# A change to a kernel

A Trainium2 kernel in Tile. Each change is traced through the code before it is run; then its result is given, and at the end why.

## The reference

~~~python
import numpy as np
import jax
import jax.numpy as jnp
def _softmax(x, axis=-1):
    return jax.nn.softmax(x, axis=axis)
def _gelu(x):
    return jax.nn.gelu(x, approximate=True)
def _silu(x):
    return jax.nn.silu(x)
def _sigmoid(x):
    return jax.nn.sigmoid(x)
def _layernorm(x, axis=-1, eps=1e-5):
    m = jnp.mean(x, axis=axis, keepdims=True)
    v = jnp.var(x, axis=axis, keepdims=True)
    return (x - m) / jnp.sqrt(v + eps)
def _scatter_add(tgt, idx, src, axis=0):
    return tgt.at[idx].add(src)
def _segment_sum(src, seg, n):
    return jax.ops.segment_sum(src, seg, n)
kernel_name = 'mk_adj_resnorm_d2_adj_512_afa544'
def setup_inputs(seed: int = 0):
    np.random.seed(seed)
    _w = jnp.asarray
    def _rec_inputs():
        import jax
        import jax.numpy as jnp
        _gk = jax.random.key(seed)
        x = -0.0002928 + 1 * jax.random.normal(jax.random.fold_in(_gk, 1), (64, 256, 512), jnp.float32)
        _a = jax.random.bernoulli(jax.random.fold_in(_gk, 2), 0.125, (256, 256))
        _af = _a.astype(jnp.float32)
        adj = _af
        return x, adj
    x, adj = _rec_inputs()
    def _L0_gnn_setup():
        import jax, jax.numpy as jnp
        import numpy as np
        B, N, D, H = (4, 2048, 512, 8)
        HD = D // H
        key = jax.random.key(seed)
        ks = jax.random.split(key, 10)
        x = jax.random.normal(ks[0], (B, N, D), dtype=jnp.float32)
        adj = (jax.random.uniform(ks[1], (N, N)) < 0.1).astype(jnp.float32)
        s = 1.0 / np.sqrt(D)
        Wq = jax.random.normal(ks[2], (D, D), dtype=jnp.float32) * s
        Wk = jax.random.normal(ks[3], (D, D), dtype=jnp.float32) * s
        Wv = jax.random.normal(ks[4], (D, D), dtype=jnp.float32) * s
        Wo = jax.random.normal(ks[5], (D, D), dtype=jnp.float32) * s
        bq = jnp.zeros((D,), jnp.float32)
        bk = jnp.zeros((D,), jnp.float32)
        bv = jnp.zeros((D,), jnp.float32)
        bo = jnp.zeros((D,), jnp.float32)
        return {'x': x, 'adj': adj, 'Wq': Wq, 'bq': bq, 'Wk': Wk, 'bk': bk, 'Wv': Wv, 'bv': bv, 'Wo': Wo, 'bo': bo}
    _L0_gnn_all = _L0_gnn_setup()
    _L0_gnn_in = {k: v for k, v in _L0_gnn_all.items() if k in ('Wq', 'bq', 'Wk', 'bk', 'Wv', 'bv', 'Wo', 'bo', )}
    del _L0_gnn_all
    def _L1_gnn_setup():
        import jax, jax.numpy as jnp
        import numpy as np
        B, N, D, O = (8, 4096, 512, 512)
        key = jax.random.key(seed)
        k1, k2, k3, k4 = jax.random.split(key, 4)
        x = jax.random.normal(k1, (B, N, D), dtype=jnp.float32)
        adj = jax.random.uniform(k2, (N, N), dtype=jnp.float32)
        weight = jax.random.normal(k3, (D, O), dtype=jnp.float32) * 0.02
        bias = jax.random.normal(k4, (O,), dtype=jnp.float32) * 0.02
        return {'x': x, 'adj': adj, 'weight': weight, 'bias': bias}
    _L1_gnn_all = _L1_gnn_setup()
    _L1_gnn_in = {k: v for k, v in _L1_gnn_all.items() if k in ('weight', 'bias', )}
    del _L1_gnn_all
    return {
        "x": x,
        "adj": adj,
        "L0_gnn_Wq": _L0_gnn_in["Wq"],
        "L0_gnn_bq": _L0_gnn_in["bq"],
        "L0_gnn_Wk": _L0_gnn_in["Wk"],
        "L0_gnn_bk": _L0_gnn_in["bk"],
        "L0_gnn_Wv": _L0_gnn_in["Wv"],
        "L0_gnn_bv": _L0_gnn_in["bv"],
        "L0_gnn_Wo": _L0_gnn_in["Wo"],
        "L0_gnn_bo": _L0_gnn_in["bo"],
        "L1_gnn_weight": _L1_gnn_in["weight"],
        "L1_gnn_bias": _L1_gnn_in["bias"],
    }
def reference(x, adj, L0_gnn_Wq, L0_gnn_bq, L0_gnn_Wk, L0_gnn_bk, L0_gnn_Wv, L0_gnn_bv, L0_gnn_Wo, L0_gnn_bo, L1_gnn_weight, L1_gnn_bias):
    import jax
    import jax.numpy as jnp
    def _L0_gnn_ref(x, adj, Wq, bq, Wk, bk, Wv, bv, Wo, bo):
        import jax, jax.numpy as jnp
        import numpy as np
        B, N, D, H = (4, 2048, 512, 8)
        HD = D // H
        b, n, d = x.shape
        q = (x @ Wq + bq).reshape(b, n, H, HD)
        k = (x @ Wk + bk).reshape(b, n, H, HD)
        v = (x @ Wv + bv).reshape(b, n, H, HD)
        scores = jnp.einsum('bqhd,bkhd->bhqk', q, k) / jnp.sqrt(jnp.float32(HD))
        scores = scores + (1.0 - adj)[None, None, :, :] * -1000000000.0
        attn = jax.nn.softmax(scores, axis=-1)
        out = jnp.einsum('bhqk,bkhd->bqhd', attn, v).reshape(b, n, d)
        return out @ Wo + bo
    def _L1_gnn_ref(x, adj, weight, bias):
        import jax, jax.numpy as jnp
        import numpy as np
        B, N, D, O = (8, 4096, 512, 512)
        y = jnp.einsum('nm,bmd->bnd', adj, x)
        out = jnp.einsum('bnd,do->bno', y, weight) + bias
        return out
    x = _layernorm(x + _L0_gnn_ref(x, adj, L0_gnn_Wq, L0_gnn_bq, L0_gnn_Wk, L0_gnn_bk, L0_gnn_Wv, L0_gnn_bv, L0_gnn_Wo, L0_gnn_bo), axis=-1)
    x = _layernorm(x + _L1_gnn_ref(x, adj, L1_gnn_weight, L1_gnn_bias), axis=-1)
    return x
~~~

## The kernel

This version passes the check below.

~~~python
import math
from contextlib import ExitStack
import concourse.bass as bass
import concourse.tile as tile
from concourse import mybir
from concourse.masks import make_identity
F32 = mybir.dt.float32
F32R = mybir.dt.float32r
I32 = mybir.dt.int32
AF = mybir.ActivationFunctionType
OP = mybir.AluOpType
AX = mybir.AxisListType
P = 128
H = 8
EPS = 1e-5
FINE = 4096.0
RHO = 4095 / 4096
CUT = 4096 / 4095 * (1 - 2.0 ** -13)
MASKED = -1000000000.0
RANGE = 1e15
def tile_adj_resnorm(tc, x, adj, wq, bq, wk, bk, wv, bv, wo, bo, w1, b1, out):
    good = fast(tc, x, adj, wq, bq, wk, bk, wv, bv, wo, bo, w1, b1, out)
    with tc.If(good < P):
        general(tc, x, adj, wq, bq, wk, bk, wv, bv, wo, bo, w1, b1, out)
def fast(tc, x, adj, wq, bq, wk, bk, wv, bv, wo, bo, w1, b1, out):
    nc = tc.nc
    B, N, D = x.shape
    HD = D // H
    DC = D // P
    NC = N // P
    NP = B // 2
    HF = D // 2
    assert B % 2 == 0 and B > 4 and D == 512 and N == 256 and HD == 64
    qscale = 1.0 / math.sqrt(HD)
    xc = x.rearrange("(t b) (c p) d -> t b c p d", b=2, p=P)
    xb = x.rearrange("(t b) (m i) (d q j) -> t d q i (b m) j", b=2, i=32, d=DC, q=4)
    xr = x.rearrange("(t b) (c p) d -> t p b c d", b=2, p=P)
    outr = out.rearrange("(t b) (c p) d -> t b p c d", b=2, p=P)
    ctx = ExitStack()
    pool = lambda name, bufs, **kw: ctx.enter_context(tc.tile_pool(name=name, bufs=bufs, **kw))
    cpool = pool("consts", 1)
    one = pool("one", 1)
    two = pool("two", 2)
    four = pool("four", 4)
    wring = pool("wr", 6)
    scratch = pool("scratch", 1, space=bass.MemoryType.DRAM)
    small = pool("small", 2)
    ps_at = pool("ps_at", 5, space=bass.MemoryType.PSUM)
    ps_mm = pool("ps_mm", 3, space=bass.MemoryType.PSUM)
    XC, XF, XP, R, Q, K, V, E, SM, O, SET, HL, ST, LN = ({} for _ in range(14))
    RAW, SCRATCH, W = {}, {}, {}
    def load_x(p, i):
        if p < NP:
            t = XC[p, i] = four.tile([P, D], F32, name="x")
            for q in range(4):
                nc.sync.dma_start(t[q * 32:(q + 1) * 32].rearrange("i (m j) -> i m j", j=32), xb[p, i, q])
    def load_r(p):
        if p < NP:
            t = two.tile([P, 2, NC, D], F32, name="r")
            nc.sync.dma_start(t, xr[p])
            R[p] = [t[:, b] for b in range(2)]
    def by_partition(b, name):
        t = cpool.tile([P, DC], F32, name=name)
        nc.sync.dma_start(t, b.rearrange("(c p) -> p c", p=P))
        return t
    def on_all(b, name):
        t = cpool.tile([P, D], F32, name=name)
        nc.sync.dma_start(t, b.partition_broadcast(P))
        return t
    STAGES = [("v", 0), ("qk1", 0), ("qk0", 1)]
    for p in range(1, NP):
        STAGES += [("v", p), ("qk1", p), ("o", p - 1), *([("qk0", p + 1)] if p + 1 < NP else []), ("l", p - 1)]
    STAGES += [("o", NP - 1), ("l", NP - 1)]
    ended = [0]
    def ring(name):
        return [wring.tile([P, 2, 2, D], F32R, name="wr") for _ in range(3)]
    def load_w(stage):
        name, p = stage
        if stage not in W and not (p == NP - 1 and name in "ol"):
            W[stage] = ring(name)
            for i in range(3):
                nc.gpsimd.dma_start(W[stage][i], SCRATCH[name, i])
    def end_stage():
        ended[0] += 1
        if ended[0] + 1 < len(STAGES) and ended[0] > 1:
            load_w(STAGES[ended[0] + 1])
    def split(raw, parts):
        high, low, diff = parts
        nc.scalar.activation(high, raw, AF.Copy, scale=CUT)
        nc.vector.scalar_tensor_tensor(low, high.bitcast(F32), -RHO, raw, op0=OP.mult, op1=OP.add)
        nc.vector.scalar_tensor_tensor(diff, high.bitcast(F32), -1 / FINE, low.bitcast(F32), op0=OP.mult, op1=OP.add)
        nc.scalar.activation(low, low.bitcast(F32), AF.Copy, scale=FINE / RHO)
    def keep(name, i, k, part):
        if (name, i) not in SCRATCH:
            SCRATCH[name, i] = scratch.tile([P, 2, 2, D], F32, name=f"{name}{i}")
        to = SCRATCH[name, i] if k is None else SCRATCH[name, i][:, k // 2, k % 2]
        nc.sync.dma_start(to, part.bitcast(F32))
    def split_in_ring(stage, k):
        name, p = stage
        if k == 0:
            W[stage] = ring(name)
        t = [w[:, k // 2, k % 2] for w in W[stage]]
        if name == "v":
            split(RAW["v", k], t)
        else:
            g, which = int(name[2]), "qk"[k // 2]
            raw = RAW[which][:, 2 * (k % 2):2 * (k % 2) + 2, g * HF:(g + 1) * HF]
            split(raw, [u.rearrange("p (k e) -> p k e", k=2) for u in t])
        if k == DC - 1:
            for i in range(3):
                keep(name, i, None, W[stage][i])
    def split_aside(name, k):
        t = [four.tile([P, D], F32R, name="sh") for _ in range(3)]
        split(RAW[name, k], t)
        for i in range(3):
            keep(name, i, k, t[i])
    ones = cpool.tile([P, 32], F32, name="ones")
    nc.gpsimd.memset(ones, 1.0)
    rows0 = []
    for i in range(4):
        t = four.tile([P, D], F32, name="o")
        nc.sync.dma_start(t, xc[0, i // 2, i % 2])
        rows0.append(t)
    for which, w in (("q", wq), ("k", wk)):
        RAW[which] = two.tile([P, DC, D], F32, name="r")
        nc.scalar.dma_start(RAW[which][:, :, 0:HF], w.rearrange("(c p) e -> p c e", p=P)[:, :, 0:HF])
    ident = one.tile([P, P], F32, name="z")
    make_identity(nc, ident)
    nc.scalar.activation(small.tile([P, 1], F32, name="table"), ones[:, 0:1], AF.Exp)
    bq_s, bk_s = by_partition(bq, "bq"), by_partition(bk, "bk")
    for k in range(DC):
        RAW["v", k] = four.tile([P, D], F32, name="sh")
        nc.sync.dma_start(RAW["v", k], wv[k * P:(k + 1) * P])
    for which, w in (("q", wq), ("k", wk)):
        nc.scalar.dma_start(RAW[which][:, :, HF:], w.rearrange("(c p) e -> p c e", p=P)[:, :, HF:])
    adj_s = two.tile([P, NC, N], F32, name="vc")
    nc.sync.dma_start(adj_s, adj.rearrange("(c p) m -> p c m", p=P))
    for i in range(4):
        load_x(1, i)
    for k in range(DC):
        RAW["o", k] = four.tile([P, D], F32, name="sl")
        nc.sync.dma_start(RAW["o", k], wo[k // 2 * HF:(k // 2 + 1) * HF].rearrange("(h a i) e -> a h i e", h=4, a=2)[k % 2])
    bv_s = cpool.tile([P, DC], F32, name="bv")
    for d in range(DC):
        nc.sync.dma_start(bv_s[:, d:d + 1], bv.rearrange("(g h a i u) -> g a h i u", h=4, a=2, i=32, u=1)[d // 2, d % 2])
    bo_s, b1_s = on_all(bo, "bo"), on_all(b1, "b1")
    for k in range(DC):
        RAW["l", k] = four.tile([P, D], F32, name="sd")
        nc.sync.dma_start(RAW["l", k], w1[k * P:(k + 1) * P])
    power = cpool.tile([P, 2], F32, name="power")
    nc.gpsimd.memset(power, -0.5)
    adjT = cpool.tile([P, NC, N], F32R, name="adjT")
    mask = adjT.bitcast(F32)
    acc = cpool.tile([P, 2, N // 32], F32, name="acc")
    def adj_t():
        pt = ps_mm.tile([P, NC, N], F32, name="mm")
        for mc in range(NC):
            for c in range(NC):
                nc.tensor.transpose(pt[:, mc, c * P:(c + 1) * P], adj_s[:, c, mc * P:(mc + 1) * P], ident)
        nc.vector.tensor_copy(adjT, pt)
        square = two.tile([P, NC, N], F32, name="vc")
        nc.vector.tensor_tensor(square, adj_s, adj_s, op=OP.mult)
        nc.vector.tensor_tensor(square, square, adj_s, op=OP.not_equal)
        nc.vector.memset(acc, 0.0)
        nc.vector.tensor_reduce(acc[:, 0, 0:1], square, AX.XY, OP.max)
        nc.vector.tensor_scalar(acc, acc, RANGE * RANGE, None, op0=OP.mult)
    def bv_wo():
        wide = one.tile([P, DC, P], F32, name="z")
        nc.vector.tensor_copy(wide, bv_s[:, :, None].to_broadcast([P, DC, P]))
        pm = ps_mm.tile([P, D], F32, name="mm")
        for d in range(DC):
            nc.tensor.matmul(pm, wide[:, d, :], RAW["o", d], start=d == 0, stop=d == DC - 1)
        nc.vector.tensor_tensor(bo_s, bo_s, pm, op=OP.add)
    def x_first(i):
        if i == 0:
            for d in range(DC):
                if d % 2 == 0:
                    t = one.tile([P, 2, D], F32, name=f"e{2 + d // 2}")
                XF[0, d] = t[:, d % 2]
        pt = ps_mm.tile([P, DC, P], F32, name="mm")
        for d in range(DC):
            nc.tensor.transpose(pt[:, d, :], rows0[i][:, d * P:(d + 1) * P], ident)
        for d in range(DC):
            to = XF[0, d][:, i * P:(i + 1) * P]
            if d % 2:
                nc.scalar.activation(to, pt[:, d], AF.Copy)
            else:
                nc.vector.tensor_copy(to, pt[:, d])
    def x_t(p, k):
        if p < NP:
            XF[p, k] = two.tile([P, D], F32, name="xT")
            nc.vector.transpose(XF[p, k], XC.pop((p, k)))
            load_x(p + 1, k)
    def x_high(p, k):
        if p < NP:
            XP[p, k] = [four.tile([P, D], F32R, name=n) for n in ("high", "low", "diff")]
            nc.scalar.activation(XP[p, k][0], XF[p, k], AF.Copy, scale=CUT)
    def rest(parts, a):
        high, low, diff = parts
        nc.vector.scalar_tensor_tensor(low, high.bitcast(F32), -RHO, a, op0=OP.mult, op1=OP.add)
        nc.vector.scalar_tensor_tensor(diff, low.bitcast(F32), -FINE, high.bitcast(F32), op0=OP.mult, op1=OP.add)
    def x_rest(p, k):
        if p < NP:
            rest(XP[p, k], XF.pop((p, k)) if p else XF[p, k])
    def set_high(name, p, b, half, a):
        free = p == NP - 1 and (name, half) != ("o", 0) and (name, b) != ("l", 1)
        names = ("high", "low", "diff") if free else ("sh", "sl", "sd")
        t = SET[name, p, b, half] = [four.tile([P, 2, N], F32R, name=n) for n in names]
        nc.scalar.activation(t[0], a, AF.Copy, scale=CUT)
    def o_high(p, b, g):
        if 0 <= p < NP:
            set_high("o", p, b, g, O[p, b, g])
    def o_rest(p, b, g):
        if 0 <= p < NP:
            rest(SET["o", p, b, g], O.pop((p, b, g)))
    def operands(name, p, j, k):
        cols = slice(j * P, (j + 1) * P)
        if name == "v":
            pairs = [(XP[p, k][i][:, cols], W["v", p][i][:, k // 2, k % 2]) for i in range(3)]
        elif name in "qk":
            g, c = divmod(j, 2)
            if p == 0 and g == 0:
                return [(RAW[name][:, k, cols], XF[p, k])]
            e = slice(c * P, (c + 1) * P)
            w = [t[:, "qk".index(name)].rearrange("p s (k e) -> p (s k) e", k=2)[:, k, e] for t in W[f"qk{g}", p]]
            pairs = [(w[i], XP[p, k][i]) for i in range(3)]
        else:
            b, c = divmod(j, 2)
            t = SET[name, p, b, k // 2]
            pairs = [(t[i][:, k % 2, c * P:(c + 1) * P], W[name, min(p, NP - 2)][i][:, k // 2, k % 2]) for i in range(3)]
        return [pairs[i] for i in (1, 0, 2)]
    def product(name, p, j):
        pm = ps_mm.tile([P, D], F32, name="mm")
        pairs = [operands(name, p, j, k) for k in range(DC)]
        n = len(pairs[0])
        for i in range(n):
            for k in range(DC):
                nc.tensor.matmul(pm, *pairs[k][i], start=i == 0 and k == 0, stop=i == n - 1 and k == DC - 1)
        scale = RHO if n == 3 else 1.0
        b, c = divmod(j, 2)
        if name in "ol":
            r = R[p][b][:, c]
            if c == 0:
                ST[p, name, b] = two.tile([P, 2], F32, name="sums")
            nc.vector.scalar_tensor_tensor(r, pm, scale, r, op0=OP.mult, op1=OP.add, accum_out=ST[p, name, b][:, c:c + 1])
        elif name == "v":
            if c == 0:
                V[p, b] = two.tile([P, NC, D], F32, name="v")
            nc.scalar.activation(V[p, b][:, c], pm, AF.Copy, scale=scale)
        else:
            T, bias = (K, bk_s) if name == "k" else (Q, bq_s)
            if c == 0:
                T[p, b] = two.tile([P, 2, 2, N], F32, name=name + "T")
            nc.scalar.activation(T[p, b][:, c].rearrange("p b i -> p (b i)"), pm, AF.Identity, bias=bias[:, j:j + 1], scale=scale)
    def values(p, g, between=()):
        if not 0 <= p < NP:
            for f, *args in between:
                f(*args)
            return
        at = ps_at.tile([P, 2, N], F32, name="at")
        for b in range(2):
            sm = SM.pop((p, g, b))
            for h in range(4):
                nc.tensor.matmul(at[h * 32:(h + 1) * 32, b, :], ones, sm[:, h % 2, h // 2, :], start=True, stop=True)
        zc = one.tile([P, 2, N], F32, name="zc")
        nc.scalar.activation(zc, at, AF.Copy)
        for f, *args in between:
            f(*args)
        vc = []
        for b in range(2):
            at = ps_at.tile([P, 2, N], F32, name="at")
            for a in range(2):
                for kc in range(NC):
                    for h in range(4):
                        col = g * HF + h * HD + a * 32
                        nc.tensor.matmul(at[h * 32:(h + 1) * 32, a, :], V[p, b][:, kc, col:col + 32],
                                         E[p, g, b, kc][:, h % 2, h // 2, :], start=kc == 0, stop=kc == NC - 1)
            vc.append(two.tile([P, 2, N], F32, name="vc"))
            nc.scalar.activation(vc[b], at, AF.Copy)
        n = 2 * N // 32
        z = one.tile([P, 2 * N], F32, name="z")
        nc.vector.transpose(z, zc.rearrange("p b n -> p (b n)"))
        z1 = z.rearrange("p (j k) -> p j k", k=32)[:, :, 0]
        rz = small.tile([P, n], F32, name="rz")
        nc.vector.reciprocal(rz, z1)
        rs = one.tile([P, 2, N], F32, name="zc")
        nc.vector.transpose(rs.rearrange("p b n -> p (b n)"), rz[:, :, None].to_broadcast([P, n, 32]))
        seen = small.tile([P, n], F32, name="seen")
        nc.gpsimd.tensor_tensor(seen, rz, z1, op=OP.add)
        total = acc.rearrange("p b j -> p (b j)")
        nc.gpsimd.tensor_tensor(total, total, seen, op=OP.add)
        for b in range(2):
            O[p, b, g] = four.tile([P, 2, N], F32, name="o")
            nc.vector.tensor_tensor(O[p, b, g], vc[b], rs[:, b, None].to_broadcast([P, 2, N]), op=OP.mult)
    def scores(p, g):
        if not 0 <= p < NP:
            return
        for b in range(2):
            for kc in range(NC):
                sc = [ps_at.tile([P, 2, N], F32, name="at") for s in range(2)]
                for a in range(2):
                    for s in range(2):
                        r = slice(s * HD, (s + 1) * HD)
                        nc.tensor.matmul(sc[s][:, a, :], K[p, g][r, a, b, kc * P:(kc + 1) * P], Q[p, g][r, a, b, :],
                                         start=True, stop=True)
                e = E[p, g, b, kc] = one.tile([P, 2, 2, N], F32, name=f"e{2 * b + kc}")
                for s in range(2):
                    nc.scalar.activation(e[:, s], sc[s], AF.Exp, scale=qscale)
    def masked(p, g, b, kc):
        if 0 <= p < NP:
            e = E[p, g, b, kc].rearrange("p s a n -> p (s a) n")
            nc.vector.tensor_tensor(e, e, mask[:, kc:kc + 1, :].to_broadcast([P, 4, N]), op=OP.mult)
    def summed(p, g, b):
        if 0 <= p < NP:
            sm = SM[p, g, b] = two.tile([P, 2, 2, N], F32, name="sm")
            nc.vector.tensor_tensor(sm, E[p, g, b, 0], E[p, g, b, 1], op=OP.add)
    def masks(p, g, b):
        return [(masked, p, g, b, 0), (masked, p, g, b, 1), (summed, p, g, b)]
    def biased(p, b, bias):
        if 0 <= p < NP:
            nc.vector.tensor_tensor(R[p][b], R[p][b], bias[:, None, :].to_broadcast([P, NC, D]), op=OP.add)
    def with_bo(p, b):
        biased(p, b, bo_s)
    def with_b1(p, b):
        biased(p, b, b1_s)
    def mean(p, name, b):
        if 0 <= p < NP:
            t = LN[p, name, b] = [small.tile([P, 2], F32, name=n) for n in ("mean", "squares", "rstd", "less")]
            nc.vector.tensor_scalar(t[0], ST.pop((p, name, b)), -1 / D, None, op0=OP.mult)
    def squared(p, name, j):
        if 0 <= p < NP:
            b, c = divmod(j, 2)
            t = LN[p, name, b]
            waste = one.tile([P, D], mybir.dt.bfloat16, name="waste")
            nc.scalar.activation(waste, R[p][b][:, c], AF.Square, bias=t[0][:, c:c + 1], accum_out=t[1][:, c:c + 1])
    def inverse(p, name, b):
        if 0 <= p < NP:
            t = LN[p, name, b]
            nc.vector.tensor_scalar(t[1], t[1], 1 / D, EPS, op0=OP.mult, op1=OP.add)
            nc.gpsimd.tensor_tensor(t[2], t[1], power, op=OP.pow)
    def less(p, name, b):
        if 0 <= p < NP:
            t = LN[p, name, b]
            nc.vector.tensor_tensor(t[3], t[0], t[2], op=OP.mult)
    def normed(p, name, j):
        if 0 <= p < NP:
            b, c = divmod(j, 2)
            t, r = LN[p, name, b], R[p][b][:, c]
            nc.scalar.activation(r, r, AF.Identity, scale=t[2][:, c:c + 1], bias=t[3][:, c:c + 1])
            if name == "l":
                if p == NP - 1:
                    nc.sync.dma_start(outr[p, b, :, c], r)
                elif c:
                    nc.sync.dma_start(outr[p, b], R[p][b])
                if j == 3:
                    load_r(p + 2)
    def hl_high(p, b, half):
        if 0 <= p < NP:
            t = HL[p, b, half] = two.tile([P, 2, NC, HF], F32R, name="hl")
            nc.scalar.activation(t[:, 0], R[p][b][:, :, half * HF:(half + 1) * HF], AF.Copy)
    def hl_low(p, b, half):
        if 0 <= p < NP:
            t = HL[p, b, half]
            nc.vector.tensor_tensor(t[:, 1], R[p][b][:, :, half * HF:(half + 1) * HF], t[:, 0].bitcast(F32), op=OP.subtract)
    def adj_x(p, b, half):
        if 0 <= p < NP:
            t = HL.pop((p, b, half))
            pm = ps_mm.tile([P, 2, N], F32, name="mm")
            for j in range(2):
                for mc in range(NC):
                    for i in range(2):
                        nc.tensor.matmul(pm[:, j, :], t[:, i, mc, j * P:(j + 1) * P], adjT[:, mc, :],
                                         start=mc == 0 and i == 0, stop=mc == NC - 1 and i == 1)
            set_high("l", p, b, half, pm)
            rest(SET["l", p, b, half], pm)
    def do(*tasks):
        for t in tasks:
            for f, *args in (t if isinstance(t, list) else [t]):
                f(*args)
    def block(name, p, j):
        if 0 <= p < NP:
            product(name, p, j)
    def stage_end(p):
        if 0 <= p < NP:
            end_stage()
    def first(w):
        q, n = w - 1, w + 1
        values(q, 1, [(squared, q - 1, "l", 2), (squared, q - 1, "l", 3)])
        scores(w, 0)
        do((inverse, q - 1, "l", 1), masks(w, 0, 0),
           (o_high, q, 0, 1), (o_high, q, 1, 1), (block, "v", w, 0), (o_rest, q, 0, 1), (o_rest, q, 1, 1),
           (less, q - 1, "l", 1), masks(w, 0, 1),
           (block, "v", w, 1), (normed, q - 1, "l", 2), (normed, q - 1, "l", 3),
           (with_bo, q, 0), (with_bo, q, 1),
           (block, "v", w, 2), (x_t, n, 0), (block, "v", w, 3), (x_t, n, 1), (stage_end, w),
           (block, "q", w, 2), (block, "k", w, 2), (block, "q", w, 3), (block, "k", w, 3), (stage_end, w),
           (x_high, n, 0), (x_high, n, 1),
           (block, "o", q, 0), (x_rest, n, 0), (x_t, n, 2), (x_high, n, 2),
           (block, "o", q, 1), (mean, q, "o", 0), (squared, q, "o", 0), (squared, q, "o", 1),
           (x_rest, n, 1), (x_t, n, 3), (inverse, q, "o", 0), (x_high, n, 3),
           (block, "o", q, 2), (x_rest, n, 2), (less, q, "o", 0), (normed, q, "o", 0), (normed, q, "o", 1),
           (block, "o", q, 3), (mean, q, "o", 1), (x_rest, n, 3), (hl_high, q, 0, 0), (hl_high, q, 0, 1), (stage_end, q))
    def second(w):
        q, n = w - 1, w + 1
        values(w, 0, [(squared, q, "o", 2), (squared, q, "o", 3), (hl_low, q, 0, 0), (hl_low, q, 0, 1)])
        scores(w, 1)
        do((inverse, q, "o", 1), (with_b1, q, 0),
           (block, "q", n, 0), (less, q, "o", 1), (normed, q, "o", 2), (normed, q, "o", 3),
           (adj_x, q, 0, 0), masks(w, 1, 0),
           (block, "k", n, 0), (hl_high, q, 1, 0), (hl_high, q, 1, 1), (hl_low, q, 1, 0), (hl_low, q, 1, 1),
           (adj_x, q, 0, 1), masks(w, 1, 1)[:1],
           (block, "q", n, 1), (with_b1, q, 1),
           (adj_x, q, 1, 0), (block, "k", n, 1), (stage_end, n), (adj_x, q, 1, 1), masks(w, 1, 1)[1:],
           (block, "l", q, 0), (block, "l", q, 1), (mean, q, "l", 0), (squared, q, "l", 0), (squared, q, "l", 1),
           (o_high, w, 0, 0), (inverse, q, "l", 0), (o_rest, w, 0, 0),
           (block, "l", q, 2), (less, q, "l", 0), (normed, q, "l", 0), (normed, q, "l", 1),
           (block, "l", q, 3), (mean, q, "l", 1), (o_high, w, 1, 0), (o_rest, w, 1, 0), (stage_end, q))
    def start():
        do(*((x_first, i) for i in range(4)))
        do((block, "q", 0, 0), (split_in_ring, ("v", 0), 0), (block, "k", 0, 0), (split_in_ring, ("v", 0), 1),
           (x_high, 0, 0), (x_high, 0, 1), (x_rest, 0, 0), (x_rest, 0, 1),
           (block, "q", 0, 1), (split_in_ring, ("v", 0), 2), (block, "k", 0, 1), (split_in_ring, ("v", 0), 3),
           (x_high, 0, 2), (x_high, 0, 3), (x_rest, 0, 2), (x_rest, 0, 3), (adj_t,))
        scores(0, 0)
        qk = lambda g, p: [(split_in_ring, (f"qk{g}", p), k) for k in range(4)]
        o, l = ([(split_aside, n, k) for k in range(4)] for n in "ol")
        do((block, "v", 0, 0), qk(1, 0)[:2], (block, "v", 0, 1), qk(1, 0)[2:], masks(0, 0, 0),
           (block, "v", 0, 2), (block, "v", 0, 3), (stage_end, 0), masks(0, 0, 1), qk(0, 1)[:2], (x_t, 1, 0), (x_t, 1, 1),
           (block, "q", 0, 2), (block, "k", 0, 2), qk(0, 1)[2:], (block, "q", 0, 3), (block, "k", 0, 3), (stage_end, 0),
           (x_high, 1, 0), (x_high, 1, 1), (x_rest, 1, 0), (x_rest, 1, 1), (x_t, 1, 2), (x_t, 1, 3),
           (x_high, 1, 2), (x_high, 1, 3), (x_rest, 1, 2), (x_rest, 1, 3))
        values(0, 0)
        scores(0, 1)
        do((bv_wo,), (block, "q", 1, 0), masks(0, 1, 0), o[:2], (block, "k", 1, 0), o[2:], masks(0, 1, 1),
           (block, "q", 1, 1), l[:2], (load_r, 0), (load_r, 1), (block, "k", 1, 1), (stage_end, 0), l[2:],
           (o_high, 0, 0, 0), (o_rest, 0, 0, 0), (o_high, 0, 1, 0), (o_rest, 0, 1, 0))
    def last():
        p, q = NP - 1, NP - 2
        values(p, 0, [(squared, q, "o", 2), (squared, q, "o", 3), (hl_low, q, 0, 0), (hl_low, q, 0, 1)])
        scores(p, 1)
        do((inverse, q, "o", 1), (with_b1, q, 0), (less, q, "o", 1),
           (normed, q, "o", 2), (normed, q, "o", 3), (adj_x, q, 0, 0), (adj_x, q, 0, 1),
           masks(p, 1, 0), (hl_high, q, 1, 0), (hl_high, q, 1, 1), (hl_low, q, 1, 0), (hl_low, q, 1, 1), (with_b1, q, 1),
           (block, "l", q, 0), masks(p, 1, 1), (block, "l", q, 1),
           (adj_x, q, 1, 0), (adj_x, q, 1, 1),
           (mean, q, "l", 0), (squared, q, "l", 0), (squared, q, "l", 1), (inverse, q, "l", 0),
           (o_high, p, 0, 0), (o_rest, p, 0, 0), (o_high, p, 1, 0), (o_rest, p, 1, 0))
        values(p, 1)
        do((less, q, "l", 0), (o_high, p, 0, 1), (o_rest, p, 0, 1), (o_high, p, 1, 1), (o_rest, p, 1, 1),
           (block, "l", q, 2), (normed, q, "l", 0), (normed, q, "l", 1), (with_bo, p, 0),
           (block, "o", p, 0), (with_bo, p, 1), (block, "o", p, 1), (mean, p, "o", 0), (squared, p, "o", 0), (squared, p, "o", 1),
           (inverse, p, "o", 0), (less, p, "o", 0), (normed, p, "o", 0), (normed, p, "o", 1),
           (block, "o", p, 2), (hl_high, p, 0, 0), (hl_high, p, 0, 1), (hl_low, p, 0, 0), (hl_low, p, 0, 1),
           (block, "o", p, 3), (mean, p, "o", 1), (squared, p, "o", 2), (squared, p, "o", 3), (inverse, p, "o", 1), (less, p, "o", 1),
           (normed, p, "o", 2), (normed, p, "o", 3),
           (block, "l", q, 3), (mean, q, "l", 1), (adj_x, p, 0, 0), (adj_x, p, 0, 1),
           (hl_high, p, 1, 0), (hl_high, p, 1, 1), (hl_low, p, 1, 0), (hl_low, p, 1, 1), (with_b1, p, 0), (with_b1, p, 1),
           (squared, q, "l", 2), (squared, q, "l", 3), (inverse, q, "l", 1), (less, q, "l", 1),
           (block, "l", p, 0), (adj_x, p, 1, 0), (adj_x, p, 1, 1), (block, "l", p, 1),
           (normed, q, "l", 2), (normed, q, "l", 3),
           (mean, p, "l", 0), (squared, p, "l", 0), (squared, p, "l", 1), (inverse, p, "l", 0), (less, p, "l", 0),
           (block, "l", p, 2), (normed, p, "l", 0), (normed, p, "l", 1), (block, "l", p, 3), (mean, p, "l", 1),
           (squared, p, "l", 2), (squared, p, "l", 3), (inverse, p, "l", 1), (less, p, "l", 1),
           (normed, p, "l", 2), (normed, p, "l", 3))
    PE, DVE, ACT = mybir.EngineType.PE, mybir.EngineType.DVE, mybir.EngineType.Activation
    with tc.manual_schedule(engines={PE}):
        start()
    with tc.manual_schedule(engines={PE, DVE, ACT}):
        for w in range(1, NP):
            first(w)
            if w < NP - 1:
                second(w)
    with tc.manual_schedule(engines={PE}):
        last()
    good = one.tile([P, 2, N // 32], F32, name="z")
    nc.vector.tensor_scalar(good, acc, RANGE, None, op0=OP.is_le)
    least = small.tile([P, 1], F32, name="table")
    nc.vector.tensor_reduce(least, good, AX.XY, OP.min)
    count = ps_mm.tile([P, 1], F32, name="mm")
    nc.tensor.matmul(count[0:32], ones, least, start=True, stop=True)
    n_good = small.tile([1, 1], mybir.dt.int32, name="n_good")
    nc.vector.tensor_copy(n_good, count[0:1])
    got = nc.values_load(n_good[0:1, 0:1], min_val=0, max_val=P,
                         skip_runtime_bounds_check_because="it counts partitions")
    ctx.close()
    return got
def general(tc, x, adj, wq, bq, wk, bk, wv, bv, wo, bo, w1, b1, out):
    nc = tc.nc
    B, N, D = x.shape
    DC, NC, G, HG = D // P, N // P, 2, H // 2
    xr = x.rearrange("b (c p) d -> b p c d", p=P)
    outr = out.rearrange("b (c p) d -> b p c d", p=P)
    with ExitStack() as ctx:
        cpool = ctx.enter_context(tc.tile_pool(name="g_consts", bufs=1))
        work = ctx.enter_context(tc.tile_pool(name="g_work", bufs=1))
        small = ctx.enter_context(tc.tile_pool(name="g_small", bufs=2))
        ps_sc = ctx.enter_context(tc.tile_pool(name="g_sc", bufs=1, space=bass.MemoryType.PSUM))
        ps_mm = ctx.enter_context(tc.tile_pool(name="g_mm", bufs=2, space=bass.MemoryType.PSUM))
        ident = cpool.tile([P, P], F32, name="g_ident")
        make_identity(nc, ident)
        def weights(w, name):
            t = cpool.tile([P, DC, D], F32, name=name)
            nc.sync.dma_start(t, w.rearrange("(c p) e -> p c e", p=P))
            return t
        def on_all(b, name):
            t = cpool.tile([P, D], F32, name=name)
            nc.sync.dma_start(t, b.partition_broadcast(P))
            return t
        def by_partition(b, name):
            t = cpool.tile([P, DC], F32, name=name)
            nc.sync.dma_start(t, b.rearrange("(c p) -> p c", p=P))
            return t
        wq_s, wk_s, wv_s = weights(wq, "g_wq"), weights(wk, "g_wk"), weights(wv, "g_wv")
        wo_s, w1_s = weights(wo, "g_wo"), weights(w1, "g_w1")
        bq_s, bk_s = by_partition(bq, "g_bq"), by_partition(bk, "g_bk")
        bv_s, bo_s, b1_s = on_all(bv, "g_bv"), on_all(bo, "g_bo"), on_all(b1, "g_b1")
        adj_s = cpool.tile([P, NC, N], F32, name="g_adj")
        nc.sync.dma_start(adj_s, adj.rearrange("(c p) m -> p c m", p=P))
        mask = cpool.tile([P, NC, N], F32, name="g_mask")
        nc.vector.tensor_scalar(mask, adj_s, -1.0, 1.0, op0=OP.mult, op1=OP.add)
        nc.vector.tensor_scalar(mask, mask, MASKED, None, op0=OP.mult)
        adjT = cpool.tile([P, NC, N], F32, name="g_adjT")
        pt = ps_mm.tile([P, NC, N], F32, name="g_mm")
        for mc in range(NC):
            for c in range(NC):
                nc.tensor.transpose(pt[:, mc, c * P:(c + 1) * P], adj_s[:, c, mc * P:(mc + 1) * P], ident)
        nc.vector.tensor_copy(adjT, pt)
        power = cpool.tile([P, 1], F32, name="g_power")
        nc.gpsimd.memset(power, -0.5)
        def flipped(to, rows, c):
            pt = ps_mm.tile([P, DC, P], F32, name="g_mm")
            for d in range(DC):
                nc.tensor.transpose(pt[:, d, :], rows[:, c, d * P:(d + 1) * P], ident)
            nc.vector.tensor_copy(to[:, :, c * P:(c + 1) * P], pt)
        def product(left, right, n):
            pm = ps_mm.tile([P, n], F32, name="g_mm")
            for d in range(DC):
                nc.tensor.matmul(pm, left(d), right(d), start=d == 0, stop=d == DC - 1)
            return pm
        def layer_norm(y, res, pm):
            nc.vector.tensor_tensor(y, pm, res, op=OP.add)
            st = small.tile([P, nc.vector.BN_STATS_DIM], F32, name="g_st")
            nc.vector.bn_stats(st, y)
            mv = small.tile([P, nc.vector.BN_AGGR_DIM], F32, name="g_mv")
            nc.vector.bn_aggr(mv, st)
            ve = small.tile([P, 1], F32, name="g_ve")
            nc.vector.tensor_scalar(ve, mv[:, 1:2], EPS, None, op0=OP.add)
            rstd = small.tile([P, 1], F32, name="g_rstd")
            nc.gpsimd.tensor_tensor(rstd, ve, power, op=OP.pow)
            nc.vector.tensor_scalar(y, y, mv[:, 0:1], rstd, op0=OP.subtract, op1=OP.mult)
        with tc.For_i(0, B, 1) as i:
            X = work.tile([P, NC, D], F32, name="g_x")
            nc.sync.dma_start(X, xr[bass.ds(i, 1)].rearrange("o p c d -> p (o c) d"))
            XT = work.tile([P, DC, N], F32, name="g_xT")
            for c in range(NC):
                flipped(XT, X, c)
            QT = work.tile([P, DC, N], F32, name="g_qT")
            KT = work.tile([P, DC, N], F32, name="g_kT")
            for w, b, to in ((wq_s, bq_s, QT), (wk_s, bk_s, KT)):
                for c in range(DC):
                    pm = product(lambda d: w[:, d, c * P:(c + 1) * P], lambda d: XT[:, d, :], N)
                    nc.vector.tensor_scalar(to[:, c, :], pm, b[:, c:c + 1], None, op0=OP.add)
            nc.vector.tensor_scalar(QT, QT, 1.0 / math.sqrt(D // H), None, op0=OP.mult)
            V = work.tile([P, NC, D], F32, name="g_v")
            for c in range(NC):
                pm = product(lambda d: XT[:, d, c * P:(c + 1) * P], lambda d: wv_s[:, d, :], D)
                nc.vector.tensor_tensor(V[:, c, :], pm, bv_s, op=OP.add)
                nc.vector.tensor_tensor(X[:, c, :], X[:, c, :], bo_s, op=OP.add)
            O = work.tile([P, NC, D], F32, name="g_o")
            for c in range(NC):
                for g in range(G):
                    sc = ps_sc.tile([P, 2, HG // 2, N], F32, name="g_sc")
                    for a in range(HG // 2):
                        for s in range(2):
                            r = slice(s * 64, (s + 1) * 64)
                            nc.tensor.matmul(sc[:, s, a, :], QT[r, g * 2 + a, c * P:(c + 1) * P],
                                             KT[r, g * 2 + a, :], start=True, stop=True)
                    e = work.tile([P, HG, N], F32, name="g_e")
                    nc.vector.tensor_tensor(e, sc.rearrange("p s a n -> p (s a) n"),
                                            mask[:, c:c + 1, :].to_broadcast([P, HG, N]), op=OP.add)
                    top = small.tile([P, HG], F32, name="g_top")
                    nc.vector.tensor_reduce(top, e, AX.X, OP.max, negate=True)
                    total = small.tile([P, HG], F32, name="g_total")
                    for j in range(HG):
                        nc.scalar.activation(e[:, j, :], e[:, j, :], AF.Exp, bias=top[:, j:j + 1],
                                             accum_out=total[:, j:j + 1])
                    rs = small.tile([P, HG], F32, name="g_rs")
                    nc.vector.reciprocal(rs, total)
                    eT = work.tile([P, NC, HG, P], F32, name="g_eT")
                    for kc in range(NC):
                        pt = ps_mm.tile([P, HG, P], F32, name="g_mm")
                        for j in range(HG):
                            nc.tensor.transpose(pt[:, j, :], e[:, j, kc * P:(kc + 1) * P], ident)
                        nc.vector.tensor_copy(eT[:, kc], pt)
                    pv = ps_mm.tile([P, HG, 64], F32, name="g_mm")
                    for j in range(HG):
                        h = g * HG + 2 * (j % 2) + j // 2
                        for kc in range(NC):
                            nc.tensor.matmul(pv[:, j, :], eT[:, kc, j, :], V[:, kc, h * 64:(h + 1) * 64],
                                             start=kc == 0, stop=kc == NC - 1)
                    for j in range(HG):
                        h = g * HG + 2 * (j % 2) + j // 2
                        nc.vector.tensor_scalar(O[:, c, h * 64:(h + 1) * 64], pv[:, j, :], rs[:, j:j + 1], None,
                                                op0=OP.mult)
            for c in range(NC):
                flipped(XT, O, c)
            for c in range(NC):
                pm = product(lambda d: XT[:, d, c * P:(c + 1) * P], lambda d: wo_s[:, d, :], D)
                layer_norm(X[:, c, :], X[:, c, :], pm)
            for d in range(DC):
                pm = ps_mm.tile([P, N], F32, name="g_mm")
                for mc in range(NC):
                    nc.tensor.matmul(pm, X[:, mc, d * P:(d + 1) * P], adjT[:, mc, :], start=mc == 0,
                                     stop=mc == NC - 1)
                nc.vector.tensor_copy(QT[:, d, :], pm)
            for c in range(NC):
                nc.vector.tensor_tensor(X[:, c, :], X[:, c, :], b1_s, op=OP.add)
                pm = product(lambda d: QT[:, d, c * P:(c + 1) * P], lambda d: w1_s[:, d, :], D)
                layer_norm(V[:, c, :], X[:, c, :], pm)
            nc.sync.dma_start(outr[bass.ds(i, 1)].rearrange("o p c d -> p (o c) d"), V)
_INS = ['x', 'adj', 'L0_gnn_Wq', 'L0_gnn_bq', 'L0_gnn_Wk', 'L0_gnn_bk', 'L0_gnn_Wv', 'L0_gnn_bv',
        'L0_gnn_Wo', 'L0_gnn_bo', 'L1_gnn_weight', 'L1_gnn_bias']
_OUTS = [((64, 256, 512), 'float32')]
def kernel(**inputs):
    import numpy as _np
    import concourse.bacc as _bacc
    import concourse.tile as _tile
    from concourse import mybir as _mybir
    from concourse.bass_utils import run_bass_kernel_spmd as _run
    nc = _bacc.Bacc("TRN2", target_bir_lowering=False, num_devices=1)
    arrays, args = {}, []
    for name in _INS:
        a = _np.ascontiguousarray(inputs[name])
        arrays[f"in_{name}_dram"] = a
        args.append(nc.dram_tensor(f"in_{name}_dram", a.shape, _mybir.dt.from_np(a.dtype), kind="ExternalInput").ap())
    for i, (shape, dtype) in enumerate(_OUTS):
        dt = _mybir.dt.from_np(_np.dtype(dtype))
        args.append(nc.dram_tensor(f"out_{i}_dram", shape, dt, kind="ExternalOutput").ap())
    with _tile.TileContext(nc) as tc:
        tile_adj_resnorm(tc, *args)
    r = _run(nc, [arrays], core_ids=[0])
    got = tuple(r.results[0][f"out_{i}_dram"] for i in range(len(_OUTS)))
    return got[0]
~~~

## The check

Each version is built for the chip and then run in the instruction-level simulator with its race detector on. The run must end, and the outputs must be finite and agree with the reference within bounds. A version can fail by a data race, a semaphore race, a deadlock, NaN or inf, wrong values, a read of memory that it has not written, or a refusal by the build. The simulator fills memory that was never written with NaN and refuses most reads of bytes that still belong to an earlier tile. Tile gives a tile its slot at its first write; tiles of one tag take their slots in the order in which the code first writes them, while other ready work may be reordered; a deadlock over slots is found when the kernel is built.

## Change 1, to the kernel above

~~~diff
--- before.py
+++ after.py
@@ -48,7 +48,7 @@
     ps_at = pool("ps_at", 5, space=bass.MemoryType.PSUM)
     ps_mm = pool("ps_mm", 3, space=bass.MemoryType.PSUM)
     XC, XF, XP, R, Q, K, V, E, SM, O, SET, HL, ST, LN = ({} for _ in range(14))
-    RAW, SCRATCH, W = {}, {}, {}
+    RAW, SCRATCH, W, ASIDE, SPARE = {}, {}, {}, {}, []
     def load_x(p, i):
         if p < NP:
             t = XC[p, i] = four.tile([P, D], F32, name="x")
@@ -56,7 +56,7 @@
                 nc.sync.dma_start(t[q * 32:(q + 1) * 32].rearrange("i (m j) -> i m j", j=32), xb[p, i, q])
     def load_r(p):
         if p < NP:
-            t = two.tile([P, 2, NC, D], F32, name="r")
+            t = SPARE.pop() if SPARE else two.tile([P, 2, NC, D], F32, name="r")
             nc.sync.dma_start(t, xr[p])
             R[p] = [t[:, b] for b in range(2)]
     def by_partition(b, name):
@@ -84,9 +84,10 @@
         ended[0] += 1
         if ended[0] + 1 < len(STAGES) and ended[0] > 1:
             load_w(STAGES[ended[0] + 1])
-    def split(raw, parts):
+    def split_high(raw, parts):
+        nc.scalar.activation(parts[0], raw, AF.Copy, scale=CUT)
+    def split_rest(raw, parts):
         high, low, diff = parts
-        nc.scalar.activation(high, raw, AF.Copy, scale=CUT)
         nc.vector.scalar_tensor_tensor(low, high.bitcast(F32), -RHO, raw, op0=OP.mult, op1=OP.add)
         nc.vector.scalar_tensor_tensor(diff, high.bitcast(F32), -1 / FINE, low.bitcast(F32), op0=OP.mult, op1=OP.add)
         nc.scalar.activation(low, low.bitcast(F32), AF.Copy, scale=FINE / RHO)
@@ -95,23 +96,37 @@
             SCRATCH[name, i] = scratch.tile([P, 2, 2, D], F32, name=f"{name}{i}")
         to = SCRATCH[name, i] if k is None else SCRATCH[name, i][:, k // 2, k % 2]
         nc.sync.dma_start(to, part.bitcast(F32))
-    def split_in_ring(stage, k):
-        name, p = stage
-        if k == 0:
+    def in_ring(f, name, p, k):
+        stage = name, p
+        if stage not in W:
             W[stage] = ring(name)
         t = [w[:, k // 2, k % 2] for w in W[stage]]
         if name == "v":
-            split(RAW["v", k], t)
+            f(RAW["v", k], t)
         else:
             g, which = int(name[2]), "qk"[k // 2]
             raw = RAW[which][:, 2 * (k % 2):2 * (k % 2) + 2, g * HF:(g + 1) * HF]
-            split(raw, [u.rearrange("p (k e) -> p k e", k=2) for u in t])
-        if k == DC - 1:
+            f(raw, [u.rearrange("p (k e) -> p k e", k=2) for u in t])
+        if f is split_rest and k == DC - 1:
             for i in range(3):
                 keep(name, i, None, W[stage][i])
-    def split_aside(name, k):
-        t = [four.tile([P, D], F32R, name="sh") for _ in range(3)]
-        split(RAW[name, k], t)
+    def ring_high(name, p, k):
+        in_ring(split_high, name, p, k)
+    def ring_rest(name, p, k):
+        in_ring(split_rest, name, p, k)
+    def aside_high(name, k):
+        if name == "o":
+            t = [four.tile([P, D], F32R, name=("sh", "sd")[(3 * k + i) % 2]) for i in range(3)]
+        else:
+            if k == 0:
+                SPARE.append(two.tile([P, 2, NC, D], F32, name="r"))
+            slots = [(3 * k + i) % 4 for i in range(3)]
+            t = [SPARE[0].bitcast(F32R)[:, u // 2, u % 2] for u in slots]
+        ASIDE[name, k] = t
+        split_high(RAW[name, k], t)
+    def aside_rest(name, k):
+        t = ASIDE.pop((name, k))
+        split_rest(RAW[name, k], t)
         for i in range(3):
             keep(name, i, k, t[i])
     ones = cpool.tile([P, 32], F32, name="ones")
@@ -145,7 +160,9 @@
         nc.sync.dma_start(bv_s[:, d:d + 1], bv.rearrange("(g h a i u) -> g a h i u", h=4, a=2, i=32, u=1)[d // 2, d % 2])
     bo_s, b1_s = on_all(bo, "bo"), on_all(b1, "b1")
     for k in range(DC):
-        RAW["l", k] = four.tile([P, D], F32, name="sd")
+        if k % 2 == 0:
+            raw_l = two.tile([P, 2, D], F32, name="hl")
+        RAW["l", k] = raw_l[:, k % 2]
         nc.sync.dma_start(RAW["l", k], w1[k * P:(k + 1) * P])
     power = cpool.tile([P, 2], F32, name="power")
     nc.gpsimd.memset(power, -0.5)
@@ -158,6 +175,7 @@
             for c in range(NC):
                 nc.tensor.transpose(pt[:, mc, c * P:(c + 1) * P], adj_s[:, c, mc * P:(mc + 1) * P], ident)
         nc.vector.tensor_copy(adjT, pt)
+    def square_adj():
         square = two.tile([P, NC, N], F32, name="vc")
         nc.vector.tensor_tensor(square, adj_s, adj_s, op=OP.mult)
         nc.vector.tensor_tensor(square, square, adj_s, op=OP.not_equal)
@@ -383,17 +401,18 @@
     def stage_end(p):
         if 0 <= p < NP:
             end_stage()
-    def first(w):
+    def first(w, rest=([], []), more=[[]] * 6):
         q, n = w - 1, w + 1
         values(q, 1, [(squared, q - 1, "l", 2), (squared, q - 1, "l", 3)])
         scores(w, 0)
-        do((inverse, q - 1, "l", 1), masks(w, 0, 0),
+        do((inverse, q - 1, "l", 1), masks(w, 0, 0), *rest,
            (o_high, q, 0, 1), (o_high, q, 1, 1), (block, "v", w, 0), (o_rest, q, 0, 1), (o_rest, q, 1, 1),
            (less, q - 1, "l", 1), masks(w, 0, 1),
            (block, "v", w, 1), (normed, q - 1, "l", 2), (normed, q - 1, "l", 3),
            (with_bo, q, 0), (with_bo, q, 1),
-           (block, "v", w, 2), (x_t, n, 0), (block, "v", w, 3), (x_t, n, 1), (stage_end, w),
-           (block, "q", w, 2), (block, "k", w, 2), (block, "q", w, 3), (block, "k", w, 3), (stage_end, w),
+           (block, "v", w, 2), (x_t, n, 0), (block, "v", w, 3), more[0], (x_t, n, 1), (stage_end, w),
+           (block, "q", w, 2), more[1], (block, "k", w, 2), more[2], (block, "q", w, 3), more[3],
+           (block, "k", w, 3), more[4], (stage_end, w),
            (x_high, n, 0), (x_high, n, 1),
            (block, "o", q, 0), (x_rest, n, 0), (x_t, n, 2), (x_high, n, 2),
            (block, "o", q, 1), (mean, q, "o", 0), (squared, q, "o", 0), (squared, q, "o", 1),
@@ -406,8 +425,8 @@
         scores(w, 1)
         do((inverse, q, "o", 1), (with_b1, q, 0),
            (block, "q", n, 0), (less, q, "o", 1), (normed, q, "o", 2), (normed, q, "o", 3),
-           (adj_x, q, 0, 0), masks(w, 1, 0),
-           (block, "k", n, 0), (hl_high, q, 1, 0), (hl_high, q, 1, 1), (hl_low, q, 1, 0), (hl_low, q, 1, 1),
+           (hl_high, q, 1, 0), (hl_high, q, 1, 1), (hl_low, q, 1, 0), (hl_low, q, 1, 1), (adj_x, q, 0, 0),
+           (block, "k", n, 0), masks(w, 1, 0),
            (adj_x, q, 0, 1), masks(w, 1, 1)[:1],
            (block, "q", n, 1), (with_b1, q, 1),
            (adj_x, q, 1, 0), (block, "k", n, 1), (stage_end, n), (adj_x, q, 1, 1), masks(w, 1, 1)[1:],
@@ -415,25 +434,26 @@
            (o_high, w, 0, 0), (inverse, q, "l", 0), (o_rest, w, 0, 0),
            (block, "l", q, 2), (less, q, "l", 0), (normed, q, "l", 0), (normed, q, "l", 1),
            (block, "l", q, 3), (mean, q, "l", 1), (o_high, w, 1, 0), (o_rest, w, 1, 0), (stage_end, q))
+    def pairs_of(high, rest, *args):
+        h, r = ([(f, *args, k) for k in range(4)] for f in (high, rest))
+        return h[:2], r[:1] + h[2:3] + r[1:2] + h[3:], r[2:]
     def start():
-        do(*((x_first, i) for i in range(4)))
-        do((block, "q", 0, 0), (split_in_ring, ("v", 0), 0), (block, "k", 0, 0), (split_in_ring, ("v", 0), 1),
-           (x_high, 0, 0), (x_high, 0, 1), (x_rest, 0, 0), (x_rest, 0, 1),
-           (block, "q", 0, 1), (split_in_ring, ("v", 0), 2), (block, "k", 0, 1), (split_in_ring, ("v", 0), 3),
-           (x_high, 0, 2), (x_high, 0, 3), (x_rest, 0, 2), (x_rest, 0, 3), (adj_t,))
+        do(*((x_first, i) for i in range(4)), *((x_high, 0, i) for i in range(4)))
+        v, qk1, qk0 = (pairs_of(ring_high, ring_rest, *stage) for stage in STAGES[:3])
+        o = pairs_of(aside_high, aside_rest, "o")
+        do((block, "q", 0, 0), (x_rest, 0, 0), (x_rest, 0, 1), v[0], (block, "k", 0, 0), (x_rest, 0, 2), v[1],
+           (block, "q", 0, 1), (x_rest, 0, 3), v[2], (block, "k", 0, 1), (adj_t,))
         scores(0, 0)
-        qk = lambda g, p: [(split_in_ring, (f"qk{g}", p), k) for k in range(4)]
-        o, l = ([(split_aside, n, k) for k in range(4)] for n in "ol")
-        do((block, "v", 0, 0), qk(1, 0)[:2], (block, "v", 0, 1), qk(1, 0)[2:], masks(0, 0, 0),
-           (block, "v", 0, 2), (block, "v", 0, 3), (stage_end, 0), masks(0, 0, 1), qk(0, 1)[:2], (x_t, 1, 0), (x_t, 1, 1),
-           (block, "q", 0, 2), (block, "k", 0, 2), qk(0, 1)[2:], (block, "q", 0, 3), (block, "k", 0, 3), (stage_end, 0),
-           (x_high, 1, 0), (x_high, 1, 1), (x_rest, 1, 0), (x_rest, 1, 1), (x_t, 1, 2), (x_t, 1, 3),
-           (x_high, 1, 2), (x_high, 1, 3), (x_rest, 1, 2), (x_rest, 1, 3))
-        values(0, 0)
+        do(masks(0, 0, 0), (block, "v", 0, 0), qk1[0], (block, "v", 0, 1), qk1[1], (block, "v", 0, 2), qk1[2],
+           (block, "v", 0, 3), (stage_end, 0), masks(0, 0, 1), (square_adj,),
+           (block, "q", 0, 2), qk0[0], (block, "k", 0, 2), qk0[1], (x_t, 1, 0), (x_t, 1, 1),
+           (block, "q", 0, 3), qk0[2], (x_high, 1, 0), (x_high, 1, 1), (block, "k", 0, 3), (stage_end, 0),
+           (x_rest, 1, 0), (x_rest, 1, 1), (load_r, 0))
+        values(0, 0, [(x_t, 1, 2), (x_t, 1, 3), (x_high, 1, 2), (x_high, 1, 3)])
         scores(0, 1)
-        do((bv_wo,), (block, "q", 1, 0), masks(0, 1, 0), o[:2], (block, "k", 1, 0), o[2:], masks(0, 1, 1),
-           (block, "q", 1, 1), l[:2], (load_r, 0), (load_r, 1), (block, "k", 1, 1), (stage_end, 0), l[2:],
-           (o_high, 0, 0, 0), (o_rest, 0, 0, 0), (o_high, 0, 1, 0), (o_rest, 0, 1, 0))
+        do((bv_wo,), (x_rest, 1, 2), (x_rest, 1, 3), (block, "q", 1, 0), masks(0, 1, 0), (block, "k", 1, 0), masks(0, 1, 1),
+           (block, "q", 1, 1), o[0], (block, "k", 1, 1), (stage_end, 0), o[1])
+        return o[2], [(f, 0, b, 0) for b in range(2) for f in (o_high, o_rest)]
     def last():
         p, q = NP - 1, NP - 2
         values(p, 0, [(squared, q, "o", 2), (squared, q, "o", 3), (hl_low, q, 0, 0), (hl_low, q, 0, 1)])
@@ -463,10 +483,13 @@
            (squared, p, "l", 2), (squared, p, "l", 3), (inverse, p, "l", 1), (less, p, "l", 1),
            (normed, p, "l", 2), (normed, p, "l", 3))
     PE, DVE, ACT = mybir.EngineType.PE, mybir.EngineType.DVE, mybir.EngineType.Activation
-    with tc.manual_schedule(engines={PE}):
-        start()
     with tc.manual_schedule(engines={PE, DVE, ACT}):
-        for w in range(1, NP):
+        left = start()
+        h, r = ([(f, "l", k) for k in range(DC)] for f in (aside_high, aside_rest))
+        first(1, left, (h[:1], r[:1] + h[1:2], r[1:2], h[2:3], r[2:3] + h[3:], []))
+        do(r[3:], (load_r, 1))
+        second(1)
+        for w in range(2, NP):
             first(w)
             if w < NP - 1:
                 second(w)
~~~

### Trace

1. The diff, hunk by hunk.
 - Names: `ASIDE` and `SPARE` are added, and `load_r` may pop an `r` tile from `SPARE`.
 - `split` becomes `split_high` (ACT) and `split_rest` (DVE, DVE, ACT).
 - `in_ring`, `ring_high` and `ring_rest` use tag `wr`. `aside_high` and `aside_rest` use tags `sh`/`sd` for "o", and a spare `r` tile for "l".
 - `RAW["l"]` moves from tag `sd` to two `hl` tiles.
 - `square_adj` is cut out of `adj_t`.
 - `first` gains `rest` and `more`. `second` moves `hl_high`/`hl_low` ahead of `adj_x(q,0,0)`.
 - `start` is reordered and returns leftovers. Most of the "l" split moves into `first(1)`.
 - PE, DVE and ACT are all manually ordered in `start`.

2. Spare `r` tile. Tag `r` has two slots, held by `RAW["q"]` and `RAW["k"]`. `load_r(0)` in `start` sees an empty `SPARE` and takes the third tile; both raw tiles have had their last trace by then (`qk0[2]`). `aside_high("l",0)` takes the fourth tile. Do the slices collide? Slots by k are 0,1,2 / 3,0,1 / 2,3,0 / 1,2,3. The order of use is h0, r0, h1, r1, h2, r2, h3, r3. h2 writes slice 2, whose k=0 content was kept in r0. h3 writes slice 1, kept in r1. r3 writes 2 and 3, kept in r2. Each reuse follows its `keep` in the trace, and Tile orders the write after the DMA's read. `load_r(1)` pops the tile after r3. No collision.

3. The "o" split on `sh`/`sd`. Twelve tiles go six to each tag of four slots. By first write, `sh` runs: k0 high, k0 diff, k2 high, k1 low, then k2 diff, k3 low. The fifth waits for the `keep` of k=0, which is traced earlier in r0. `RAW["v"]` (also `sh`) has its last read in `v[2]`. r2 and r3 run through `*rest` before the first `o_high`, so the `RAW["o"]` tiles in `sl` are free by then. That closes.

4. `x_high(1,0)` is now ahead of `block("k",0,3)`. Can this deadlock? Its `high` tile is the fifth of four, so ACT waits for the last reader of `XP[0,0]`, the k03 matmuls on PE. Those need an `mm` slot; q02, k02 and q03 hold three, and q02's evacuation lies earlier on ACT. PE therefore finishes k03 without anything later on ACT, and the wait is met.

5. `second`: `hl_high(q,1,1)` on ACT waits for `adj_x(q,0,1)` on PE. The PE order is `q n 0`, `adj_x00`, `k n 0`, `adj_x01`. The fourth `mm` tile takes the slot of `q n 0`, evacuated earlier on ACT. Its operand `hl(q,0,1)` was finished inside `values`. `adj_x00` itself must wait for nothing later on ACT. No cycle.

6. `RAW["l"]` in `hl`. Tile 0 holds k=0,1 and tile 1 holds k=2,3, each 4 KiB per partition like the `hl` tile of `hl_high`. `hl_high(0,0,1)` at the end of `first(1)` needs tile 1, whose last reader is the first DVE instruction of r3, after `first(1)`. DVE reaches it after `x_rest(2,3)`, needing only the earlier h3 and x_high from ACT. It is a wait across engines, and it resolves.

7. Are the "l" parts all in `SCRATCH` before they are read? `more` is `(h[:1], r[:1] + h[1:2], r[1:2], h[2:3], r[2:3] + h[3:], [])`. So inside `first(1)` only r0, r1 and r2 run. r3 runs in `do(r[3:], (load_r, 1))` after `first(1)` returns. The reader is `load_w`, so its call must be counted.
 `STAGES` is: 0 v0, 1 qk1 of 0, 2 qk0 of 1, 3 v1, 4 qk1 of 1, 5 o0, 6 qk0 of 2, 7 l0.
 `end_stage` adds one and loads `STAGES[ended[0] + 1]`.
 - `start`: ended 1 loads nothing; 2 loads v1; 3 loads qk1 of 1.
 - `first(1)`: after "v" 1, ended 4 loads o0; all four "o" parts were traced through `*rest`. After qk1 of 1, ended 5 loads qk0 of 2, kept in `start`. The final `(stage_end, q)` with q=0 makes ended 6 and calls `load_w(("l", 0))`.

8. That last call executes `nc.gpsimd.dma_start(W[stage][i], SCRATCH[name, i])` for i=0,1,2 over the whole `[P, 2, 2, D]` tile. `SCRATCH["l", i]` exists, since `keep` made it at k=0, so there is no missing key. Slices [0,0], [0,1] and [1,0] hold k=0,1,2. Slice [1,1], for k=3, is written only by `nc.sync.dma_start(to, part.bitcast(F32))` in r3, traced later. Tile takes its dependencies from trace order: r3's store becomes a write after that read, and is made to wait for it. No schedule can put the store first.

9. Consequence. The three loads of l0 fetch 128 x 512 elements each that nothing has written, in a pool tile of DRAM. The simulator fills such memory with NaN. `operands("l", 0, j, 3)` hands `W["l",0][i][:, 1, 1]` to the matmuls of `block("l",0,·)` in `second(1)`, so pairs 0's outputs would be NaN if the run got so far. l1 and later reload after r3 and would be right. In the earlier version `l[2:]` ran in `start`, well before ended reached 6, so that the read was covered there.

10. Remaining places. `square_adj` still reads `adj_s` before `values(0,0)` needs a third `vc` tile. `acc` is set there before the first `total` addition. `bv_wo` reads `RAW["o"]`, still live. `e2`/`e3`, holding `XF[0]`, are free after `block("k",0,1)` and `x_rest(0,3)`, before `scores(0,0)` reuses them. The default `more` of six empty lists is only read.

11. Weighing. The slot waits in steps 4 to 6 all resolve, so the build should get through. The certain fault is the load of `SCRATCH["l", i]` ahead of its k=3 quarter: a read of never-written memory on every schedule. It is expected to be met as that read; its NaN reaching the "l" products is the second way it could be reported.

Verdict before the run: it reads memory that it has not written, or goes out of bounds (chance of passing: 4 in 100).

### Result

The version produced NaN or inf.

~~~text
NonfiniteError: l0_1013 has 65536 nan elements, 25%
~~~

## Trying a fix

Steps 7 to 9 found it: `l0_1013` is likely `SCRATCH["l", 0]`, named `l0`. Its 65536 NaN, 25%, equal the 128 x 512 quarter `[:, 1, 1]`. r3 must be traced before the last `stage_end` of `first(1)`; `more[4]`, directly behind h3, keeps the slice order.

~~~diff
--- before.py
+++ after.py
@@ -487,6 +487,6 @@
         left = start()
         h, r = ([(f, "l", k) for k in range(DC)] for f in (aside_high, aside_rest))
-        first(1, left, (h[:1], r[:1] + h[1:2], r[1:2], h[2:3], r[2:3] + h[3:], []))
-        do(r[3:], (load_r, 1))
+        first(1, left, (h[:1], r[:1] + h[1:2], r[1:2], h[2:3], r[2:3] + h[3:] + r[3:]))
+        load_r(1)
         second(1)
         for w in range(2, NP):
~~~

All three k=3 stores of "l" now precede `load_w(("l", 0))` in the trace, so Tile makes the loads wait for them. No tile or byte is added. DVE needs h3 and the stores of k=2, neither of which depends on later DVE work; `hl_high(0, 0, 1)` finds its slot released sooner. The remaining risk is a slot cycle or race that the NaN hid, elsewhere in the new manual order. A pass is likely. Chance of passing: 88 in 100.

The patched version passed the check.

The run confirms that with r3 in `more[4]` the check passes; the patched version was not run on a chip. The patch cures the fault and keeps the change. It gives up only the late place of r3, which now stands ahead of `(x_high, n, 0)` on the ordered DVE and ACT. Any place behind h3 and ahead of the last `(stage_end, q)`, such as behind `(block, "o", q, 0)`, would likely serve as well.

## Why change 1 failed

Tile takes dependencies from trace order, by its own rule: a load traced before a store is not made to wait for it, and the store waits for the load instead. The first kernel was protected because `l[:2]` and `l[2:]` both ran in `start()`.

A chip would be harmed too (not run): `block("l", 0, j)` would multiply by whatever bytes the DRAM tile held.

The trace in hindsight. The cause was right: steps 7 and 8 decided it, and they hold. Step 11 expected the fault to be met as a read of never-written memory and named NaN as the second way of reporting; the message reports it as NaN, in the scratch tile itself and not in the "l" products.

The program ran, so the build found no slot deadlock, which settles the doubts of steps 4 to 6 for the failing version. The patched version passed, so the NaN hid no second fault that this check finds.

To carry over. When the stores to a scratch tile are moved later in the code, find the first load of that tile, by counting the calls where a counter such as `ended` drives it, and check that the store of every slice it reads is traced before it.
